# A change to a kernel

A Trainium2 kernel in raw Bass. Each change is traced through the code before it is run; then its result is given, and at the end why.

## The inputs

The reference program's inputs, by name, type and shape:

~~~text
x: float32 [3125, 128]
src: int32 [103125]
dst: int32 [103125]
edge_attr_64: float32 [103125, 64]
L0_gnn_W1: float32 [128, 128]
L0_gnn_b1: float32 [128]
L0_gnn_W2: float32 [128, 128]
L0_gnn_b2: float32 [128]
L1_gnn_W: float32 [128, 128]
L1_gnn_att: float32 [4, 32]
L2_gnn_gamma: float32 [128]
L2_gnn_beta: float32 [128]
L2_gnn_Wl: float32 [128, 256]
L2_gnn_bl: float32 [256]
L2_gnn_Wr: float32 [128, 256]
L2_gnn_br: float32 [256]
L2_gnn_att: float32 [2, 128]
L2_gnn_res_W: float32 [128, 128]
L2_gnn_bias: float32 [128]
L3_gnn_k2f_W: float32 [64, 128]
L3_gnn_Wi: float32 [128, 128]
L3_gnn_bi: float32 [128]
L3_gnn_Wj: float32 [128, 128]
L3_gnn_bj: float32 [128]
L3_gnn_res_int_W1: float32 [3, 128, 128]
L3_gnn_res_int_b1: float32 [3, 128]
L3_gnn_res_int_W2: float32 [3, 128, 128]
L3_gnn_res_int_b2: float32 [3, 128]
L3_gnn_dense_W: float32 [128, 128]
L3_gnn_dense_b: float32 [128]
L3_gnn_u: float32 [128]
L3_gnn_res_at_W1: float32 [2, 128, 128]
L3_gnn_res_at_b1: float32 [2, 128]
L3_gnn_res_at_W2: float32 [2, 128, 128]
L3_gnn_res_at_b2: float32 [2, 128]
~~~

## The kernel

This version passes the check below. Parts that the changes do not touch are left out, as marked.

~~~python
import math
from contextlib import ExitStack
import numpy as np
import concourse.bass as bass
from concourse import mybir
ALU = mybir.AluOpType
ACT = mybir.ActivationFunctionType
AX = mybir.AxisListType
F32 = mybir.dt.float32
I32 = mybir.dt.int32
BF16 = mybir.dt.bfloat16
FP16 = mybir.dt.float16
P = 128
F = 128
WIN = 20
PARTS = 3
WROWS = WIN * PARTS
HROWS = 64
SUB = 4
TILE = P * SUB
SENT = SUB - 1
RING = 4
DEEP = 6
# ... lines 24 to 28 left out
CHUNK = 512
# ... lines 30 to 33 left out
ADDS = 3
LN_EPS = 1e-5
HEADS1 = 4
HEADS2 = 2
STRIDE1 = WIN
STRIDE2 = 32
def ceil_div(a, b):
    return -(-a // b)
class Tile:
    def __init__(self, t, slot, rounds):
        self.t, self.slot, self.rounds = t, slot, rounds
        self.two = slot % 2
def over_tiles(eng, tiles, stages, head=1, ring=RING):
    full = tiles // ring
    def step(s_round, s_slot, static):
        for lag, stage in stages:
            slot = (s_slot - lag) % ring
            rounds = s_round if s_slot >= lag else s_round - 1
            t = rounds * ring + slot
            if not static or 0 <= t < tiles:
                stage(Tile(t, slot, rounds))
    for s in range(head * ring):
        step(s // ring, s % ring, True)
    with eng.Fori(head, full) as i:
        for s in range(ring):
            step(i, s, False)
    for s in range(full * ring, tiles + max(lag for lag, _ in stages)):
        step(s // ring, s % ring, True)
def wait_count(eng, sem, count):
    if not isinstance(count, int) or count > 0:
        eng.wait_ge(sem, count)
# ... lines 65 to 69 left out
        self.tiles = ins["src_flat"].shape[0]
        self.last_stage = ExitStack()
    def sb(self, name, shape, dt=F32):
        return self.ctx.enter_context(self.nc.sbuf_tensor(name, shape, dt))
class Heads:
    def __init__(self, k, layer, heads, stride, tiles):
        self.heads, self.stride, self.cells = heads, stride, heads * stride
# ... lines 77 to 87 left out
    def sem(self, name):
        s = self.ctx.enter_context(self.nc.semaphore(f"{self.name}_{name}"))
        self.sems.append(s)
        return s
# ... lines 92 to 118 left out
def load_everything(k):
    nc, ins = k.nc, k.ins
    B, T, N = k.blocks, k.tiles, k.n_nodes
    k.bank = [k.ctx.enter_context(nc.psum_tensor(f"bank{i}", [P, CHUNK], F32)) for i in range(BANKS)]
# ... lines 123 to 129 left out
    k.scores = k.partial[:, N:N + 4 * T * SUB]
# ... lines 131 to 133 left out
    k.cells = B * WIN
    nq = T * SUB
    k.src_low, k.src_high, k.cell = (k.scores[:, i * nq:(i + 1) * nq] for i in range(3))
    k.src_i = k.scores[:, 3 * nq:4 * nq].bitcast(I32)
# ... lines 138 to 140 left out
    k.first = k.sb("first", [P, T])
# ... lines 142 to 155 left out
    k.rows = k.wide[:, :, :].rearrange("p a n -> p (a n)")[:, 0:T * WIN]
    k.best = k.sb("best", [1, 2 * HEADS1])
# ... lines 158 to 160 left out
    k.soft2 = Heads(k, 2, HEADS2, STRIDE2, T)
# ... lines 162 to 165 left out
    k.iota_c = k.sb("iota_c", [P, k.cells], FP16)
# ... lines 167 to 195 left out
    more = room[:, 2 * SUB * 2 * F + TILE:].bitcast(BF16)
    k.more_windows = [more[:, i * 2 * F:(i + 1) * 2 * F] for i in range(2)]
    k.more_places = more[:, 4 * F:4 * F + TILE]
    k.counts = [a[:, :, :].rearrange("p a n -> p (a n)").bitcast(FP16)[:, 0:GROUP * k.cells].rearrange(
        "p (t c) -> p t c", c=k.cells) for a in (k.wide, k.fab)]
    k.cell_hot = [k.g[i][:, :, :].rearrange("p j f -> p (j f)").bitcast(FP16)[:, 0:SUB * k.cells].rearrange(
        "p (j c) -> p j c", c=k.cells) for i in range(RING)]
    k.low_hot = [k.zact[i % 2][:, i // 2, :].bitcast(FP16)[:, 0:TILE].rearrange("p (j n) -> p j n", n=P)
# ... lines 204 to 206 left out
    k.attr = [rows[:, 0:2 * P] for rows in k.edge_rows]
# ... lines 208 to 215 left out
    k.sums = [nc.dram_tensor(f"sums{j}", [N + P, F], F32).ap() for j in range(SENT)]
    k.all_counts = nc.dram_tensor("counts", [T, P, k.cells], FP16).ap()
# ... lines 218 to 221 left out
    matrices, rows, columns = (k.sb(name, [P, ins[name].shape[1]]) for name in ("matrices", "rows", "columns"))
    k.w = {}
    for packed, names in ((early_matrices, k.names["early_matrices"]), (early_rows, k.names["early_rows"]),
                          (matrices, k.names["matrices"]), (rows, k.names["rows"]), (columns, k.names["columns"])):
        at = 0
        for name, width in names:
            k.w[name] = packed[:, at:at + width]
            at += width
    k.twice = k.w["twice"]
    k.att1 = k.sb("att1", [F, HEADS1])
    one, two = k.soft1, k.soft2
    k.att_loads = [(columns[:, :], ins["columns"])]
    k.late_loads = [(early_matrices, ins["early_matrices"]),
                    (early_rows, ins["early_rows"].to_broadcast([P, ins["early_rows"].shape[1]])),
                    (matrices[:, :], ins["matrices"]),
                    (rows[:, :], ins["rows"].to_broadcast([P, ins["rows"].shape[1]]))]
# ... lines 238 to 242 left out
    with Stage(k, "setup") as st:
        loaded, made, flat = st.sem("loaded"), st.sem("made"), st.sem("flat")
        cast = st.sem("cast")
        with st.block() as block:
            @block.sync
            def _(sp):
                with nc.allow_non_contiguous_dma(reason="first destinations"):
# ... lines 250 to 253 left out
            def _(pool):
# ... lines 255 to 272 left out
                pool.memset(k.best[:, :], 0.0).then_inc(flat, 1)
# ... lines 274 to 293 left out
                pool.affine_select(out=two.own[:, :], in_=two.own[:, :], compare_op=ALU.is_ge, fill=0.0,
                                   base=0, pattern=[[-STRIDE2, HEADS2]], channel_multiplier=1).then_inc(flat, 1)
# ... lines 296 to 309 left out
                pool.affine_select(out=two.own[:, :], in_=two.own[:, :], compare_op=ALU.is_ge, fill=0.0,
                                   base=STRIDE2 - 1, pattern=[[STRIDE2, HEADS2]],
# ... lines 312 to 319 left out
            def _(dve):
# ... lines 321 to 325 left out
                for table in (two.place, two.own):
                    dve.tensor_copy(table[two.cells:2 * two.cells, :], table[0:two.cells, :])
# ... lines 328 to 338 left out
                dve.tensor_copy(k.first[:, :], k.first_i[:, :])
# ... lines 340 to 343 left out
def place_windows(k):
    nc, T = k.nc, k.tiles
    with Stage(k, "windows") as st:
        placed, local = st.sem("placed"), st.sem("local")
        with st.block() as block:
            @block.vector
            def _(dve):
                dve.tensor_scalar(k.base[:, :], k.first[:, :], k.win_off[:, 0:1], None, ALU.add).then_inc(placed, 1)
# ... lines 352 to 368 left out
class Locals:
    def __init__(self, st):
        self.placed, self.local, self.limited = st.sem("placed"), st.sem("local"), st.sem("limited")
        self.turned, self.copied, self.stored = st.sem("local_turned"), st.sem("local_copied"), st.sem("local_stored")
def place(k, dve, lo):
    dve.tensor_scalar(k.base[:, :], k.first[:, :], k.win_off[:, 0:1], None, ALU.add).then_inc(lo.placed, 1)
# ... lines 375 to 383 left out
    for b, at, n in local_blocks(k):
        pe.transpose(k.bank[b][0:n, 0:P], k.local[:, at:at + n], k.ident[:, :]).then_inc(lo.turned, 1)
def copy_locals(k, act, lo):
    for b, at, n in local_blocks(k):
        act.wait_ge(lo.turned, b + 1)
        act.copy(local_copies(k)[0:n, at:at + P], k.bank[b][0:n, 0:P]).then_inc(lo.copied, 1)
def store_locals(k, sp, lo):
    flat = k.local_rows.rearrange("t (j e) -> (t j) e", e=P)
    for b, at, n in local_blocks(k):
        sp.wait_ge(lo.copied, b + 1)
        sp.dma_start(flat[at:at + n, :], local_copies(k)[0:n, at:at + P]).then_inc(lo.stored, 16)
    sp.wait_ge(lo.stored, 16 * len(local_blocks(k)))
def choose_passes(k, n_edges):
# ... lines 397 to 399 left out
    with Stage(k, "choice") as st:
        counted, summed, step = st.sem("counted"), st.sem("summed"), st.sem("step")
        with st.block() as block:
            @block.vector
            def _(dve):
# ... lines 405 to 414 left out
                dve.tensor_scalar(k.first[:, :], k.first[:, :], k.small[:, 1:2], None, ALU.mult)
# ... lines 416 to 432 left out
class Rows:
    def __init__(self, weight, bias, table, parts):
        self.weight, self.bias, self.table, self.parts = weight, bias, table, parts
        self.width = weight.shape[1]
def project(k, name, src, jobs, clears=(), residual=None, late=(), fetch=()):
    J, cs = len(jobs), chunks(k.n_nodes)
    width = jobs[0].width
    per = CHUNK // width
    units = [(lo, min(lo + per, k.blocks)) for lo in range(0, k.blocks, per)]
    U, S = len(units), RING
# ... lines 443 to 449 left out
    def rows(u, i):
        n = columns(u)
        kept = held[:, u * CHUNK:u * CHUNK + n] if jobs[i].table is not None else flat(u % S)[:, 0:n]
        return kept.rearrange("p (b f) -> p b f", f=width)
# ... lines 454 to 461 left out
    with Stage(k, name) as st:
        ready, taken, cut1, cut2 = st.sem("ready"), st.sem("taken"), st.sem("cut1"), st.sem("cut2")
        rounded = [st.sem(f"rounded{c}") for c in range(PARTS)]
        stored, kept = [st.sem(f"stored{i}") for i in range(S)], st.sem("kept")
# ... lines 466 to 468 left out
        with st.block() as block:
# ... lines 470 to 485 left out
            def _(dve):
                for n in range(U + 2):
                    if n < U:
                        for i, job in enumerate(jobs):
                            dve.wait_ge(ready, n * J + i + 1)
                            if job.table is None:
                                wait_count(dve, cut1, n + 1 - S)
                            got = bank(n * J + i)[:, 0:columns(n)].rearrange("p (b f) -> p b f", f=width)
                            if job.bias is None:
                                dve.tensor_copy(rows(n, i), got).then_inc(taken, 1)
                            else:
                                dve.tensor_tensor(rows(n, i), got, job.bias.unsqueeze(1).to_broadcast(
# ... lines 498 to 512 left out
            def _(act):
                for n in range(U + 2):
                    if n < U:
                        act.wait_ge(taken, n * J + split + 1)
                        wait_count(act, stored[n % S], 16 * (n // S))
                        act.copy(piece(n)[:, :, 0, :], rows(n, split)).then_inc(rounded[0], 1)
# ... lines 519 to 530 left out
            def _(pool):
                for ap, value in clears:
                    pool.memset(ap, value).then_inc(pool_cleared, 1)
                for n in range(U):
                    pool.wait_ge(rounded[0], n + 1)
                    wait_count(pool, rounded[2], n + 1 - S)
                    pool.tensor_tensor(rest(n), rows(n, split), piece(n)[:, :, 0, :], ALU.subtract).then_inc(cut1, 1)
# ... lines 538 to 545 left out
            def _(sp):
                def store_rows(u):
                    lo, hi = units[u]
                    for i, job in enumerate(jobs):
                        if job.table is not None:
                            sp.wait_ge(taken, u * J + i + 1)
                            sp.dma_start(job.table[lo * P:hi * P, :].rearrange("(b p) f -> p b f", p=P),
                                         rows(u, i)).then_inc(kept, 16)
# ... lines 554 to 565 left out
                wait_count(sp, kept, 16 * U * sum(job.table is not None for job in jobs))
# ... lines 567 to 569 left out
def split_rows(k, name, rows, rest, parts, late=(), clears=()):
    width = rows.shape[1] // k.blocks
# ... lines 572 to 575 left out
    with Stage(k, name) as st:
        rounded, left = ([st.sem(f"rounded{c}") for c in range(PARTS)],
                         [st.sem(f"left{c}") for c in range(PARTS - 1)])
        with st.block() as block:
            @block.scalar
            def _(act):
                for g in range(G):
                    act.copy(cut(parts[0], g), cut(rows, g)).then_inc(rounded[0], 1)
# ... lines 584 to 588 left out
            def _(dve):
                for c in range(PARTS - 1):
                    for g in range(G):
# ... lines 592 to 594 left out
                        dve.tensor_tensor(cut(rest, g), cut(rows if c == 0 else rest, g), cut(parts[c], g),
                                          ALU.subtract).then_inc(left[c], 1)
            @block.sync
            def _(sp):
                for table, zeros, zeroed in clears:
                    sp.dma_start(table, zeros).then_inc(zeroed, 16)
                for landed, count in late:
                    sp.wait_ge(landed, count)
        st.sems.extend(landed for landed, count in late)
# ... lines 604 to 610 left out
    apart, both, spread_in, var, root, offset = (room[:, (6 + i) * B:(7 + i) * B] for i in range(6))
# ... lines 612 to 715 left out
                            mm = pe.transpose(k.bank[g][:, (b - at.start) * P:(b - at.start + 1) * P], dst[:, b, :],
                                              k.ident[:, :])
                        mm.then_inc(turned_ready, 1)
def gathered(k, slot, width):
    return k.g[slot][:, :, :].rearrange("p j f -> p (j f)")[:, 0:SUB * width].rearrange(
        "p (j f) -> p j f", f=width)
def gather(k, pool, table, g, gathers_begun, rows_loaded, t):
    pool.sem_inc(gathers_begun, 1)
    for j in range(SUB):
        mine = k.sources[:, t.t * SUB + j:t.t * SUB + j + 1]
        pool.indirect_dma_start(out=g[:, j, :], out_offset=None, in_=table,
                                in_offset=bass.IndirectOffsetOnAxis(ap=mine, axis=0)
                                ).then_inc(rows_loaded[t.slot][j], 16)
def gather_sems(st, ring=RING):
    rows_loaded = [[st.pool_dma_sem(f"rows_loaded{i}_{j}") for j in range(SUB)] for i in range(ring)]
    return st.sem("gathers_begun"), rows_loaded
def window_base(k, eng, t):
    return eng.value_load(k.base_i[0:1, bass.ds(t.t, 1)], min_val=0, max_val=k.n_nodes - WIN)
def repeated(k, one_pass, rows=False):
    reset_windows(k)
    with k.nc.Fori(0, k.passes):
        if not rows:
# ... lines 738 to 740 left out
def count_degrees(k):
# ... lines 742 to 744 left out
    held = k.acc[:, :, :].rearrange("p a n -> p (a n)").bitcast(FP16)
    more = k.h[:, :, :].rearrange("p b f -> p (b f)").bitcast(FP16)
    room = held.shape[1] // (T * SUB)
    same = [(held if w < room else more)[:, w % room * T * SUB:(w % room + 1) * T * SUB] for w in range(W)]
    spare = [k.g[i][:, :, :].rearrange("p j f -> p (j f)") for i in range(DEEP)]
    local = spare[0].bitcast(FP16)[:, 0:T * SUB]
    one = spare[0].bitcast(FP16)[:, T * SUB:T * SUB + 1]
# ... lines 752 to 754 left out
    per_low = spare[2].bitcast(FP16).shape[1] // P
    high_hot = spare[5].bitcast(FP16)[:, 0:items * B].rearrange("p (c n) -> p c n", n=B)
# ... lines 757 to 759 left out
    def low_hot(c, n):
        flat = spare[2 + c // per_low].bitcast(FP16)
        return flat[0:n, c % per_low * P:(c % per_low + 1) * P]
    def one_pass():
        with Stage(k, "deg") as st:
            placed, local_ready, same_ready = st.sem("placed"), st.sem("local_ready"), st.sem("same_ready")
            turned, taken, numbered, step = st.sem("turned"), st.sem("taken"), st.sem("numbered"), st.sem("step")
            group_tallied, copied = st.sem("group_tallied"), st.sem("copied")
            low_ready, high_ready, added = st.sem("low_ready"), st.sem("high_ready"), st.sem("added")
            with st.block() as block:
                @block.vector
                def _(dve):
                    dve.tensor_scalar(k.base[:, :], k.first[:, :], k.win_off[:, 0:1], None,
# ... lines 773 to 811 left out
                    for g, group in enumerate(groups):
                        dve.wait_ge(copied, len(halves) * (g + 1))
# ... lines 814 to 850 left out
                def _(act):
# ... lines 852 to 855 left out
                    for g, group in enumerate(groups):
                        act.wait_ge(group_tallied, g + 1)
                        for i, (at, n) in enumerate(halves):
                            mine = slice(i * W + group.start, i * W + group.stop)
                            act.copy(found[0:n, mine], k.bank[2 + g][0:n, mine]).then_inc(copied, 1)
# ... lines 861 to 863 left out
    with Stage(k, "roots") as st:
        rooted, att_masked = st.sem("rooted"), st.sem("att_masked")
        with st.block() as block:
            @block.vector
            def _(dve):
# ... lines 869 to 876 left out
                for h in range(HEADS2):
                    dve.tensor_copy(k.soft2.att[h][:, h * STRIDE2:h * STRIDE2 + WIN],
# ... lines 879 to 890 left out
def over_groups(eng, tiles, lags, body):
# ... lines 892 to 898 left out
    head = ceil_div(deepest + 2, 2)
    for g in range(2 * head):
        body(*[static(g - lag) for lag in lags])
    with eng.Fori(head, full // 2) as pair:
# ... lines 903 to 975 left out
def keep_block_sums(k, act, summed, added, kept, g):
    act.wait_ge(summed, g.g + 1)
    wait_count(act, added, g.t - GROUP)
    act.copy(kept_sums(k, g), k.bank[4 + g.par][:, 0:g.size * WIN]).then_inc(kept, 1)
def add_windows(k, pool, kept, adds_begun, added, g):
    pool.wait_ge(kept, g.g + 1)
# ... lines 982 to 984 left out
        for i, at in enumerate(window_bases(k, pool, g.t + lo, n)):
# ... lines 986 to 989 left out
def build_counts(k, parts):
    def one_pass():
        count_cells(k)
        with Stage(k, "build") as st:
            hot_ready, counted, evicted = st.sem("hot_ready"), st.sem("counted"), st.sem("evicted")
            summed, kept, adds_begun, added = st.sem("summed"), st.sem("kept"), st.sem("adds_begun"), st.sem("added")
            stored = [st.sem(f"stored{i}") for i in range(2)]
            away_ready, low_ready = st.sem("away_ready"), st.sem("low_ready")
            away = [buf[:, 0:P].bitcast(FP16) for buf in k.onehot_t[0:2]]
            with st.block() as block:
# ... lines 1000 to 1009 left out
                def _(pool):
                    def adds(now):
                        if now is not None:
                            add_windows(k, pool, kept, adds_begun, added, now)
# ... lines 1014 to 1016 left out
                def _(pe):
                    def counts_and_sums(now, past):
                        if past is not None:
                            wait_count(pe, kept, past.g - 1)
# ... lines 1021 to 1035 left out
                def _(act):
# ... lines 1037 to 1047 left out
                    def evict(now, past):
                        if past is not None:
                            keep_block_sums(k, act, summed, added, kept, past)
# ... lines 1051 to 1098 left out
def sum_counted(k, parts):
    def one_pass():
        T, again = k.tiles, k.counts[1][:, 0, :]
        with Stage(k, "counted") as st:
# ... lines 1103 to 1107 left out
            summed, kept, adds_begun, added = st.sem("summed"), st.sem("kept"), st.sem("adds_begun"), st.sem("added")
            thirds = [(i * GROUP // 3, (i + 1) * GROUP // 3) for i in range(3)]
            def first(now):
# ... lines 1111 to 1114 left out
            with st.block() as block:
                @block.sync
                def _(sp):
# ... lines 1118 to 1137 left out
                    def load(now):
                        if now is None:
                            return
                        if first(now):
# ... lines 1142 to 1149 left out
                def _(dve):
                    dve.tensor_scalar(k.base[:, :], k.first[:, :], k.win_off[:, 0:1], None, ALU.add).then_inc(placed, 1)
# ... lines 1152 to 1160 left out
                def _(pe):
# ... lines 1162 to 1165 left out
                    def sums(now):
# ... lines 1167 to 1169 left out
                        wait_count(pe, kept, now.g - 1)
                        for i, (lo, hi) in enumerate(thirds if first(now) else [(0, now.size)]):
                            if first(now) and i == 1:
                                pe.wait_ge(second_there, 1)
                            if first(now) and i == 2:
# ... lines 1175 to 1178 left out
                    over_groups(pe, k.tiles, (0,), sums)
                @block.scalar
                def _(act):
# ... lines 1182 to 1184 left out
                    def keep(now):
                        if now is not None:
                            keep_block_sums(k, act, summed, added, kept, now)
                    over_groups(act, k.tiles, (0,), keep)
                @block.gpsimd
                def _(pool):
                    pool.wait_ge(limited, 1)
                    def adds(now):
                        if now is not None:
                            add_windows(k, pool, kept, adds_begun, added, now)
                    over_groups(pool, k.tiles, (0,), adds)
                    pool.wait_ge(added, k.tiles)
    repeated(k, one_pass, rows=True)
def half_rounds(t):
    return t.rounds * 2 + (1 if t.slot >= 2 else 0)
def load_pair(k, sp, table, ends, pairs, windows, dst_loaded, win_loaded, pair):
    width = table.shape[2]
# ... lines 1202 to 1204 left out
    for i, at in enumerate(ends):
        slot = 2 * pair.slot + i
        sp.dma_start(windows[slot][0:WROWS, 0:width],
                     table[bass.ds(at, WIN), :, :].rearrange("n c f -> (n c) f")).then_inc(win_loaded[slot], 16)
def load_window(k, sp, table, at, dst_loaded, win_loaded, t):
    width = table.shape[2]
    sp.dma_start(k.dst_row[t.slot][0:HROWS, :],
                 k.local_rows[bass.ds(t.t, 1), :].to_broadcast([HROWS, TILE])).then_inc(dst_loaded[t.slot], 16)
    sp.dma_start(k.window[t.slot][0:WROWS, 0:width],
                 table[bass.ds(at, WIN), :, :].rearrange("n c f -> (n c) f")).then_inc(win_loaded[t.slot], 16)
# ... lines 1215 to 1217 left out
def scatter_filtered(k, table):
# ... lines 1219 to 1224 left out
    def one_pass():
        load_sources(k)
        with Stage(k, "filt") as st:
# ... lines 1228 to 1235 left out
            copied, msg_ready, same_ready = st.sem("copied"), st.sem("msg_ready"), st.sem("same_ready")
# ... lines 1237 to 1249 left out
            with st.block() as block:
                @block.sync
                def _(sp):
                    def loads(t):
# ... lines 1254 to 1256 left out
                        load_window(k, sp, table, at, dst_loaded, win_loaded, t)
# ... lines 1258 to 1266 left out
                    over_tiles(sp, k.tiles, [(0, loads)])
                @block.tensor
                def _(pe):
                    def rows(t):
                        pe.wait_ge(onehot_t_ready, t.t + 1)
                        pe.wait_ge(win_loaded[t.slot], (t.rounds + 1) * 16)
                        wait_count(pe, msg_ready, t.t)
                        pe.sem_inc(products_begun, 1)
                        for j in range(SUB):
                            mm = pe.matmul(rows_bank[:, j * F:(j + 1) * F],
                                           k.onehot_t[t.two][:, j * P:(j + 1) * P],
                                           k.window[t.slot][:, 0:F], start=True, stop=True)
                        mm.then_inc(rows_ready, 1)
                    def filters(t):
                        pe.wait_ge(attr_loaded[t.two], (half_rounds(t) + 1) * 16)
                        pe.wait_ge(copied, t.t + 1)
# ... lines 1283 to 1287 left out
                    def dense(t, c):
                        first = isinstance(t.t, int) and t.t == 0 and c == 0
                        for b in range(full):
                            pe.matmul(k.bank[b][:, :], k.split[t.two][:, c, :],
                                      k.source_hot[t.two][:, b * CHUNK:(b + 1) * CHUNK], start=first,
# ... lines 1293 to 1316 left out
                    over_tiles(pe, k.tiles, [(1, filters), (2, dense_front), (0, rows), (2, dense_back)])
                @block.scalar
                def _(act):
                    def copy_rows(t):
                        act.wait_ge(rows_ready, t.t + 1)
                        wait_count(act, msg_ready, t.t - 1)
                        act.copy(k.zact[t.two][:, 0, :], rows_bank[:, :]).then_inc(copied, 1)
# ... lines 1324 to 1336 left out
                    over_tiles(act, k.tiles, [(1, split), (0, copy_rows), (2, copy_out)])
                @block.vector
                def _(dve):
                    def onehots(t):
# ... lines 1341 to 1343 left out
                    def messages(t):
                        wait_count(dve, joined, t.t - 1)
                        dve.wait_ge(copied, t.t + 1)
# ... lines 1347 to 1391 left out
                    over_tiles(dve, k.tiles, [(1, messages), (0, onehots), (1, source_hots), (1, places),
# ... lines 1393 to 1401 left out
                def _(pool):
                    def scatter(t):
                        pool.wait_ge(out_ready, t.t + 1)
                        pool.wait_ge(row_ready, t.t + 1)
                        for j in range(SENT):
                            wait_count(pool, scattered[1 - t.two][j], (half_rounds(t) + t.two) * 16)
                            pool.sem_inc(begun, 1)
                            pool.indirect_dma_start(
                                out=k.sums[j], out_offset=bass.IndirectOffsetOnAxis(
# ... lines 1411 to 1413 left out
                    over_tiles(pool, k.tiles, [(2, scatter)])
# ... lines 1415 to 1417 left out
    repeated(k, one_pass, rows=True)
class Part:
    def __init__(self, k, g):
        self.g, self.first = g, g * 2 * DEEP
        self.size = min(2 * DEEP, k.tiles - self.first) if isinstance(g, int) else 2 * DEEP
# ... lines 1423 to 1425 left out
    def columns(self, table):
        return table[:, bass.ds(self.first, self.size)]
class RunningMerge:
    STEPS = 9
    def __init__(self, k, st):
        self.k, self.a, self.heads, self.cells = k, k.soft1, HEADS1, k.soft1.cells
        self.planes = k.partial[:, :].rearrange("p (z t n) -> p z t n", z=2, n=WIN)
        self.new, self.change = k.best[0:1, 0:HEADS1], k.best[0:1, HEADS1:2 * HEADS1]
# ... lines 1434 to 1447 left out
    def spread_best(self, pe, part, bank):
        pe.wait_ge(self.step, self.at(part, 4))
        return pe.matmul(bank[:, 320:320 + 2 * self.heads], self.k.ones[0:1, :], self.k.best[0:1, :], start=True,
# ... lines 1451 to 1473 left out
    def take_best(self, dve, bank):
        k, cells, heads = self.k, self.cells, self.heads
        best, change = bank[:, 320:320 + heads], bank[:, 320 + heads:320 + 2 * heads]
        dve.tensor_tensor(k.small[0:cells, 4:4 + heads], best[0:cells, :],
# ... lines 1478 to 1482 left out
        k, cells, heads = self.k, self.cells, self.heads
# ... lines 1484 to 1488 left out
    def spread_columns(self, dve, part):
        k, cells, n = self.k, self.cells, part.size
        dve.wait_ge(self.raised, part.g + 1)
        sums, factors = part.columns(k.weight_sum[0:cells, :]), part.columns(k.factor)
        place = self.a.place[:, :].unsqueeze(1).to_broadcast([cells, n, WIN])
        dve.tensor_tensor(sums, sums, factors, ALU.mult).then_inc(self.step, 1)
# ... lines 1495 to 1497 left out
        dve.tensor_tensor(k.sum_cells[:, 0:n * WIN].rearrange("p (t n) -> p t n", n=WIN),
                          sums.unsqueeze(2).to_broadcast([cells, n, WIN]), place, ALU.mult).then_inc(self.step, 1)
    def scale_piece(self, dve, part, i, bank):
        lo, hi = part.piece(i)
        tiles = bass.ds(part.first + lo, hi - lo)
# ... lines 1503 to 1506 left out
    def add_tiles(self, dve, part, lo, hi):
        k = self.k
        for i, at in zip(range(lo, hi), window_bases(k, dve, part.first + lo, hi - lo)):
            wait_count(dve, self.added, part.first + i)
            w = k.acc[:, :, bass.ds(at, WIN)]
            dve.tensor_tensor(w, w, self.planes[:, :, bass.ds(part.first + i, 1), :].rearrange("p z t n -> p z (t n)"),
                              ALU.add).then_inc(self.added, 1)
    def raise_change(self, act, part):
        k, cells, heads = self.k, self.cells, self.heads
# ... lines 1516 to 1520 left out
    def rescale(self, act, part, i):
        k, half = self.k, self.k.n_nodes // 2
        act.wait_ge(self.raised, part.g + 1)
        wait_count(act, self.added, part.first)
        lo = i % 2 * half
        lanes, factor = (slice(0, P), k.small[:, 1:2]) if i < 2 else (slice(0, self.heads), k.small[0:self.heads, 2:3])
        sums = k.acc[lanes, i // 2, lo:lo + half]
        act.mul(sums, sums, factor).then_inc(self.rescaled, 1)
# ... lines 1529 to 1593 left out
    def tail_reads(self, dve, kept):
# ... lines 1595 to 1612 left out
        dve.wait_ge(self.added, last.first)
        dve.tensor_scalar(k.acc[:, 0, :], k.acc[:, 0, :], k.small[:, 1:2], None, ALU.mult).then_inc(self.rescaled, 1)
        dve.wait_ge(kept, k.tiles)
# ... lines 1616 to 1627 left out
def attend(k, name, a, table, table_dst):
    gat = a.zs > 1
    width = F * a.zs
    cells, heads, stride = a.cells, a.heads, a.stride
    ring, held = (DEEP + 2, DEEP + 2) if gat else (2 * DEEP, DEEP)
    pairs = [pair[:, :] for pair in k.dst_pair] + ([k.more_pair] if gat else [])
    windows = [window[:, :] for window in k.window] + (k.more_windows if gat else [])
    places = [hot[:, :] for hot in k.onehot_t] + [k.more_places if gat else k.zact[0][:, 1, :].bitcast(BF16)[:, 0:TILE]]
    def rows(t):
        if gat:
            return (k.g + k.more_g)[t.slot]
        both = k.g[t.slot // 2][:, :, :].rearrange("p j f -> p (j f)")
        return both[:, t.slot % 2 * TILE:(t.slot % 2 + 1) * TILE].rearrange("p (j f) -> p j f", f=F)
# ... lines 1641 to 1647 left out
    def held_rounds(t):
        return t.rounds * (ring // held) + t.slot // held
    def lanes(t):
        first = t.two * cells if gat else 0
        return slice(first, first + cells)
    def z_bank(t, h):
        return k.bank[h * 2 + t.two]
# ... lines 1655 to 1671 stand in the diff
        return k.raised[t.two][lanes(t), :]
    with Stage(k, name) as st:
        gathers_begun, rows_loaded = gather_sems(st, ring)
# ... lines 1675 to 1677 left out
        onehot_t_ready, z_ready, slope_ready, act_ready = (st.sem("onehot_t_ready"), st.sem("z_ready"),
                                                           st.sem("slope_ready"), st.sem("act_ready"))
        score_ready, top_found, top_ready = st.sem("score_ready"), st.sem("top_found"), st.sem("top_ready")
        raised_ready, turned, weight_ready = st.sem("raised_ready"), st.sem("turned"), st.sem("weight_ready")
        sums_ready, kept = st.sem("sums_ready"), st.sem("kept")
        copied, sums_turned = st.sem("copied"), st.sem("sums_turned")
        cells_ready, top_turned, top_kept, best = (st.sem("cells_ready"), st.sem("top_turned"),
                                                   st.sem("top_kept"), st.sem("best"))
        lo = Locals(st)
        merge = None if gat else RunningMerge(k, st)
        with st.block() as block:
            @block.sync
            def _(sp):
# ... lines 1691 to 1697 left out
                over_tiles(sp, k.tiles // 2, [(0, loads)], head=2, ring=held // 2)
            @block.gpsimd
            def _(pool):
                for n in range(k.tiles):
                    t = Tile(n, n % ring, n // ring)
                    wait_count(pool, sums_ready, n + 1 - ring)
                    gather(k, pool, table, rows(t), gathers_begun, rows_loaded, t)
            @block.tensor
            def _(pe):
                turn_locals(k, pe, lo)
                def features(t):
                    pe.wait_ge(win_loaded[t.slot % held], (held_rounds(t) + 1) * 16)
                    pe.wait_ge(onehot_t_ready, t.t + 1)
                    wait_count(pe, act_ready, t.t - 1)
                    g = rows(t)
                    for j in range(SUB):
                        pe.wait_ge(rows_loaded[t.slot][j], (t.rounds + 1) * 16)
# ... lines 1715 to 1723 left out
                def scores(t):
                    wait_count(pe, raised_ready, t.t - 1)
                    pe.sem_inc(scores_begun, 1)
                    pe.matmul(score_bank(t), a.far[:, :], place_hot(t)[0:HROWS, :], start=True, stop=gat,
                              skip_group_check=gat)
                    pe.wait_ge(act_ready, t.t + 1)
                    if gat:
                        for h in range(heads):
                            mm = pe.matmul(score_bank(t)[own_cells(h), :], a.att[h][:, own_cells(h)],
                                           k.zact[t.two][:, h, :], start=False, stop=True, skip_group_check=True)
                    else:
                        mm = pe.matmul(score_bank(t), a.att[0][:, :], k.zact[t.two][:, 0, :], start=False, stop=True)
# ... lines 1736 to 1742 stand in the diff
                    for j in range(SUB):
                        mm = pe.transpose(weight_bank(t)[:, j * cells:(j + 1) * cells],
                                          raised(t)[:, j * P:(j + 1) * P], k.ident[lanes(t), lanes(t)])
# ... lines 1746 to 1759 stand in the diff
                    if gat:
                        for j in range(SUB):
                            for h in range(heads):
# ... lines 1763 to 1765 left out
                        for j in range(SUB):
                            mm = pe.matmul(sum_bank(t), g[:, j, :], weights(t)[:, j, :], start=(j == 0),
                                           stop=(j == SUB - 1))
# ... lines 1769 to 1780 stand in the diff
                    merge.tail_turns(pe)
            @block.scalar
            def _(act):
                copy_locals(k, act, lo)
                def activate(t):
                    act.wait_ge(z_ready, t.t + 1)
                    wait_count(act, score_ready, t.t - 1)
                    if gat:
# ... lines 1789 to 1792 left out
                def raise_scores(t):
# ... lines 1794 to 1797 left out
                def copy_sums(t):
                    act.wait_ge(sums_ready, t.t + 1)
                    wait_count(act, sums_turned, t.t - 1)
                    act.copy(k.tile_rows[t.two][:, :], sum_bank(t)).then_inc(copied, 1)
                def keep_sums(t):
# ... lines 1803 to 1807 left out
                            sum_bank(t)[h * c:(h + 1) * c, h * stride:h * stride + WIN])
                    m.then_inc(kept, 1)
                def merge_steps(t):
                    merge.beside_keeping(act, t)
                if gat:
                    over_tiles(act, k.tiles, [(3, raise_scores), (1, activate), (5, copy_sums)], ring=ring)
                else:
                    over_tiles(act, k.tiles, [(3, raise_scores), (1, activate), (5, keep_sums),
                                              (5, merge_steps)], head=3, ring=ring)
                    merge.tail_raise(act)
            @block.vector
            def _(dve):
                place(k, dve, lo)
                dve.wait_ge(lo.limited, 1)
                if merge:
                    dve.wait_ge(lo.turned, len(local_blocks(k)))
                    dve.memset(k.partial[:, k.tiles * WIN:2 * k.tiles * WIN], 0.0)
                def onehots(t):
# ... lines 1826 to 1828 left out
                def leaky(t):
# ... lines 1830 to 1834 left out
                def tops(t):
# ... lines 1836 to 1841 left out
                    if gat:
# ... lines 1843 to 1847 left out
                def edge_weights(t):
                    dve.wait_ge(turned, t.t + 1)
                    if merge:
                        if t.slot == 9 and (not isinstance(t.rounds, int) or t.rounds > 0):
                            dve.wait_ge(kept, t.rounds * ring)
                        merge.read_turn(dve, t, merge_bank(t))
                    wait_count(dve, sums_ready, t.t - 1)
                    dve.tensor_copy(k.edge_rows[t.two][:, 0:SUB * cells], weight_bank(t)).then_inc(weight_ready, 1)
                    if merge:
                        merge.behind_turn(dve, t)
                def best_of_nodes(t):
                    at = window_base(k, dve, t)
                    dve.wait_ge(top_turned, t.t + 1)
                    dve.tensor_copy(k.rows[0:heads, bass.ds(t.t * WIN, WIN)], top_bank(t)).then_inc(top_kept, 1)
                    wait_count(dve, best, t.t)
                    m = k.node_top[:, bass.ds(at, WIN)]
                    dve.tensor_tensor(m, m, top_bank(t), ALU.max).then_inc(best, 1)
                def keep_sums(t):
                    dve.wait_ge(sums_turned, t.t + 1)
                    dve.tensor_copy(a.partial[:, :, bass.ds(t.t, 1), :].rearrange("p z t n -> p z (t n)"),
# ... lines 1868 to 1874 stand in the diff
                    merge.tail_reads(dve, kept)
def scale_columns(k, dve, a, out, columns, g):
    n = g.size
    return dve.tensor_tensor(out[0:a.lanes, 0:n * WIN].rearrange("p (t n) -> p t n", n=WIN),
                             columns[0:a.lanes, bass.ds(g.t, n)].unsqueeze(2).to_broadcast([a.lanes, n, WIN]),
                             a.place[:, :].unsqueeze(1).to_broadcast([a.lanes, n, WIN]), ALU.mult)
def tiles_of(flat, g):
    return flat[:, bass.ds(g.t * WIN, g.size * WIN)]
def merge_gat(k):
    a, heads, cells = k.soft2, HEADS2, k.soft2.cells
    flat = k.rows[0:heads, :]
    half = GROUP // 2
    with Stage(k, "gatm") as st:
# ... lines 1888 to 1899 left out
        def lower_and_add(eng, now, past, first, last, lowered, add):
            lo, hi = own_tiles(now, first, last)
            size = 0 if past is None else past.size
            share = MERGED // 2
            for b in range(0, GROUP // MERGED):
# ... lines 1905 to 1907 left out
                tops = window_bases(k, eng, now.t + lowers.start, len(lowers)) if lowers else []
                for i in range(MERGED):
                    if i < len(adds):
                        add(adds[i], ends[i])
                    if i % 2 == 0 and i // 2 < len(lowers):
                        m = lower(eng, now, lowers[i // 2], tops[i // 2])
# ... lines 1914 to 1917 left out
        with st.block() as block:
# ... lines 1919 to 1970 left out
            def _(pool):
                def rows(now, past):
                    if past is not None:
                        pool.wait_ge(rows_ready, past.g + 1)
                    def add(i, at):
                        wait_count(pool, rows_added, past.t + i)
                        z = k.node_sum[:, bass.ds(at, WIN)]
                        pool.tensor_tensor(z, z, kept_rows(past)[:, i * WIN:(i + 1) * WIN],
                                           ALU.add).then_inc(rows_added, 1)
                    lower_and_add(pool, now, past, half, GROUP, lowered[1], add)
                over_groups(pool, k.tiles, (0, 2), rows)
                pool.wait_ge(rows_added, k.tiles)
def divide_additive(k):
    B, heads, c = k.blocks, HEADS1, F // HEADS1
# ... lines 1985 to 2029 left out
    B, heads = k.blocks, HEADS2
# ... lines 2031 to 2093 left out
def gcn_layer(k):
# ... lines 2095 to 2102 left out
    clears = [(table[0:N, :].rearrange("(b p) f -> p b f", p=P), zeros.unsqueeze(1).to_broadcast([P, B, F]), k.zeroed)
              for table in k.sums] + [(table[N:N + P, :], zeros, k.zeroed) for table in k.sums]
# ... lines 2105 to 2110 left out
def first_convolution(k, parts):
    units = [(lo // P, hi // P) for lo, hi in chunks(k.n_nodes)]
    U = len(units)
    rows, room, sums = k.wide[:, 0, :], k.wide[:, 1, :], k.acc[:, 0, :]
# ... lines 2115 to 2120 left out
    with Stage(k, "conv1") as st:
# ... lines 2122 to 2124 left out
        left, kept = [st.sem(f"left{c}") for c in range(PARTS - 1)], st.sem("kept")
        with st.block() as block:
            @block.tensor
            def _(pe):
                def products(u):
                    wait_count(pe, shifted, u + 1 - 4)
                    for i, b in enumerate(range(*units[u])):
                        mm = pe.matmul(product_bank(u)[:, i * P:(i + 1) * P], sums[:, b * P:(b + 1) * P],
                                       k.w["L0_gnn_W1"][:, :], start=True, stop=True)
                    mm.then_inc(product_ready, 1)
                def turns(u):
                    pe.wait_ge(scaled, u + 1)
                    wait_count(pe, kept, u + 1 - 4)
                    for i, b in enumerate(range(*units[u])):
                        mm = pe.transpose(turned_bank(u)[:, i * P:(i + 1) * P], rows[:, b * P:(b + 1) * P],
# ... lines 2140 to 2147 left out
            def _(dve):
# ... lines 2149 to 2156 left out
                def scale(u):
                    dve.wait_ge(shifted, u + 1)
                    lo, hi = units[u]
                    dve.scalar_tensor_tensor(
                        out=columns(rows, u).rearrange("p (b f) -> p b f", f=F),
# ... lines 2162 to 2168 left out
            def _(act):
                def keep(u):
                    act.wait_ge(turned, u + 1)
                    act.copy(columns(sums, u), turned_bank(u)[:, 0:(units[u][1] - units[u][0]) * P]).then_inc(kept, 1)
                for n in range(U + 3):
                    if n < U:
                        act.wait_ge(scaled, n + 1)
                        act.copy(columns(parts[0], n), columns(rows, n)).then_inc(rounded[0], 1)
# ... lines 2177 to 2184 left out
            def _(pool):
                for n in range(U + 1):
                    if n < U:
                        pool.wait_ge(rounded[0], n + 1)
                        pool.tensor_tensor(columns(room, n), columns(rows, n), columns(parts[0], n),
# ... lines 2190 to 2199 left out
def second_convolution(k):
# ... lines 2201 to 2204 left out
    logits, sums = k.wide[:, 0, :].rearrange("p (b f) -> p b f", f=F), k.acc[:, 0, :]
    top, total, inverse = k.stat, k.stat2, k.inverse[:, 0:k.blocks]
    with Stage(k, "conv2") as st:
# ... lines 2208 to 2210 left out
        with st.block() as block:
            @block.tensor
            def _(pe):
                for u, (lo, hi) in enumerate(units):
                    for b in range(lo, hi):
                        mm = pe.matmul(k.bank[u][:, (b - lo) * P:(b - lo + 1) * P], sums[:, b * P:(b + 1) * P],
# ... lines 2217 to 2269 left out
def additive_layer(k):
# ... lines 2271 to 2275 left out
    repeated(k, one_pass, rows=True)
    divide_additive(k)
def gat_layer(k):
# ... lines 2279 to 2287 left out
    def one_pass():
        attend(k, "gat", k.soft2, k.table2, k.parts2)
        merge_gat(k)
    repeated(k, one_pass, rows=True)
# ... lines 2292 to 2340 left out
def ssp_chain(k, name, layers, soft, shifted):
# ... lines 2342 to 2345 left out
    kept = [last is None or last.residual is not None for last in lasts]
    of_rows = [sum(kept[:i]) * C for i in range(len(layers) + 1)]
    by_pool = [kept[n // C] and n % C % 2 == 1 for n in range(len(steps))]
# ... lines 2349 to 2356 left out
    with Stage(k, name) as st:
# ... lines 2358 to 2360 left out
        with st.block() as block:
# ... lines 2362 to 2393 left out
            def _(dve):
                def cap(n, layer, lo, hi):
                    wait_count(dve, ready, n + 1 - C)
                    if kept[n // C]:
# ... lines 2398 to 2423 left out
                dve.wait_ge(scaled, 2 + len(layers) - sum(kept))
# ... lines 2425 to 2431 left out
def load_sources(k):
# ... lines 2433 to 2435 left out
    k.earlier = k.fb[:, 0:SENT * P].rearrange("p (j e) -> p j e", e=P)
    N = k.n_nodes
# ... lines 2438 to 2562 left out
def kernel(**inputs):
# ... lines 2564 to 2571 left out
    blocks, tiles = ceil_div(n, P), ceil_div(n_edges, 2 * TILE) * 2
# ... lines 2573 to 2611 left out
    ins = {name: nc.dram_tensor(f"in_{name}", a.shape, _mybir.dt.from_np(a.dtype), kind="ExternalInput").ap()
# ... lines 2613 to 2617 left out
~~~

## The check

Each version is built for the chip and then run in the instruction-level simulator with its race detector on. The run must end, and the outputs must be finite and agree with the reference within bounds. A version can fail by a data race, a semaphore race, a deadlock, NaN or inf, wrong values, a read of memory that it has not written, or a refusal by the build. The simulator fills memory that was never written with NaN and refuses most reads of bytes that still belong to an earlier tile. The race detector takes semaphore waits and drains, with what follows from them, as order. Queue order serves between TensorE's matmuls and transposes, except in the row-tile case below; on another engine it does not order a compute instruction's write after an earlier compute instruction's read, whatever the distance. It also counts as data races, when nothing orders them, two engines on one PSUM bank and 32-partition quadrant, reads included; two matmuls from different row tiles of one tiling mode into one bank and quadrant; and two Pool instructions in which different Q7 cores both read or both write the same 16 partitions, the cores being counted from each operand's start partition. A wait on an engine's compute instruction covers its earlier compute instructions. Most reads of SBUF or PSUM bytes last written under another tensor's name are refused, padding included.

## Change 1, to the kernel above

~~~diff
--- before.py
+++ after.py
@@ -1655,17 +1655,22 @@
     def score_bank(t):
         return k.bank[4 if gat else 2 + t.two][lanes(t), :]
     def weight_bank(t):
-        return k.bank[5 if gat else 4 + t.two][:, 0:SUB * cells]
+        if gat:
+            return k.bank[5][:, t.two * SUB * cells:(t.two + 1) * SUB * cells]
+        return k.bank[4 + t.two][:, 0:SUB * cells]
     def merge_bank(t):
         return k.bank[4 + t.two][:, :]
     def sum_bank(t):
-        return k.bank[6][0:cells, 0:F] if gat else k.bank[6 + t.two][:, 0:cells]
+        if gat:
+            return k.bank[6][0:cells, t.two * F:(t.two + 1) * F]
+        return k.bank[6 + t.two][:, 0:cells]
     def turned_bank(t):
-        return k.bank[7][:, 0:cells]
+        return k.bank[7][:, t.two * cells:(t.two + 1) * cells]
     def own_cells(h):
         return slice(h * stride, (h + 1) * stride)
     def top_bank(t):
-        return k.bank[6][cells:cells + heads, 0:WIN]
+        first = cells + t.two * STRIDE2
+        return k.bank[6][first:first + heads, 0:WIN]
     def weights(t):
         return k.edge_rows[t.two][:, 0:SUB * cells].rearrange("p (j c) -> p j c", c=cells)
     def raised(t):
@@ -1736,7 +1741,7 @@
                     mm.then_inc(score_ready, 1)
                 def turn(t):
                     pe.wait_ge(raised_ready, t.t + 1)
-                    wait_count(pe, weight_ready, t.t if gat else t.t - 1)
+                    wait_count(pe, weight_ready, t.t - 1)
                     pe.sem_inc(turns_begun, 1)
                     if merge:
                         merge.beside_turn(pe, t, merge_bank(t))
@@ -1746,14 +1751,14 @@
                     mm.then_inc(turned, 1)
                 def turn_top(t):
                     pe.wait_ge(cells_ready, t.t + 1)
-                    wait_count(pe, best, t.t)
-                    wait_count(pe, top_kept, t.t)
+                    wait_count(pe, best, t.t - 1)
+                    wait_count(pe, top_kept, t.t - 1)
                     pe.sem_inc(turns_begun, 1)
                     pe.matmul(top_bank(t), a.own[lanes(t), :], k.top_cells[lanes(t), :], start=True,
                               stop=True).then_inc(top_turned, 1)
                 def sums(t):
                     pe.wait_ge(weight_ready, t.t + 1)
-                    wait_count(pe, copied if gat else kept, t.t if gat else t.t - 1)
+                    wait_count(pe, copied if gat else kept, t.t - 1)
                     if merge:
                         merge.finish_spreads(pe, t)
                     g = rows(t)
@@ -1769,12 +1774,12 @@
                     mm.then_inc(sums_ready, 1)
                 def turn_sums(t):
                     pe.wait_ge(copied, t.t + 1)
-                    wait_count(pe, kept, t.t)
+                    wait_count(pe, kept, t.t - 1)
                     pe.sem_inc(turns_begun, 1)
                     pe.transpose(turned_bank(t), k.tile_rows[t.two][:, :],
                                  k.ident[0:cells, 0:cells]).then_inc(sums_turned, 1)
                 if gat:
-                    over_tiles(pe, k.tiles, [(3, scores), (1, features), (6, turn_sums), (4, turn_top), (4, turn),
+                    over_tiles(pe, k.tiles, [(3, scores), (1, features), (7, turn_sums), (4, turn_top), (4, turn),
                                              (5, sums)], ring=ring)
                 else:
                     over_tiles(pe, k.tiles, [(3, scores), (1, features), (4, turn), (5, sums)], head=3, ring=ring)
@@ -1868,7 +1873,7 @@
                                     turned_bank(t).rearrange(
                                         "p (z c) -> p z c", z=heads)[:, :, 0:WIN]).then_inc(kept, 1)
                 if gat:
-                    over_tiles(dve, k.tiles, [(3, tops), (0, onehots), (6, keep_sums), (1, leaky),
+                    over_tiles(dve, k.tiles, [(3, tops), (0, onehots), (7, keep_sums), (1, leaky),
                                               (4, best_of_nodes), (4, edge_weights)], ring=ring)
                 else:
                     over_tiles(dve, k.tiles, [(0, onehots), (3, tops), (4, edge_weights)], head=3, ring=ring)
~~~

### Trace

1. The hunks, in order.
- `weight_bank`: gat moves from bank 5 columns 0:256 to columns `t.two * 256` onward (cells = 2 * 32 = 64, SUB = 4).
- `sum_bank`: gat, bank 6 partitions 0:64, columns 0:128 or 128:256.
- `turned_bank`: bank 7, columns 0:64 or 64:128.
- `top_bank`: bank 6, partitions 64:66 or 96:98, columns 0:20.
- `turn`: waits `weight_ready` at t-1 instead of t for gat.
- `turn_top`: `best` and `top_kept` at t-1 instead of t.
- `sums`: `copied` at t-1 instead of t for gat.
- `turn_sums`: `kept` at t-1 instead of t.
- PE and DVE lists: lag of `turn_sums` and of `keep_sums` goes from 6 to 7, ring = DEEP + 2 = 8.

2. Sizes and operands. Bank 5 now ends at column 512, exactly one 2 KiB bank. Bank 6 partitions 96:98 lie inside 128, and output start 96 is a legal column tile. Bank 7 uses 128 of 512 columns. Nothing is out of bounds. The non-gat returns are unchanged: bank `4 + t.two` and `6 + t.two`. In the non-gat pass the waits also come out as before, since the old expressions gave t-1 there.

3. Lag 7 with ring 8. In round 1 of the hardware loop, slot 0 gives slot (0-7) % 8 = 1 and round 0, hence t = 1; slot 7 gives t = 8. The static head gives t = 0 at step 7. The tail runs to tiles + 7, so the last tile is served on both engines. The index arithmetic holds.

4. Does the new lag make a cycle? At step s, PE runs `scores(s-3)`, `features(s-1)`, `turn_sums(s-7)`, `turn_top(s-4)`, `turn(s-4)`, `sums(s-5)`. ACT runs `copy_sums(s-5)` last, with `wait_count(act, sums_turned, t.t - 1)` = s-6, met by `turn_sums(s-7)` in PE step s. That needs `copied` >= s-6, from `copy_sums(s-7)` in ACT step s-2. Ahead of it on PE, `scores(s-3)` needs `act_ready` s-2, from DVE step s-2, and `raised_ready` s-4. DVE `keep_sums(s-7)` needs `sums_turned` s-6, PE step s, whose printed predecessors need `onehot_t_ready` s, from DVE step s-1. `edge_weights(s-4)` needs `sums_ready` s-5, PE step s-1. No cycle appears in the printed waits.

5. `top_bank`: can PE write tile t while DVE reads tile t-1? For t = 1, PE writes partitions 96:98 and DVE `best_of_nodes(0)` reads 64:66. These are different quadrants of bank 6, and the Trainium skill's PSUM page says different quadrants of one bank may be accessed at once. Tile 2 returns to 64:66 after `best` >= 1 and `top_kept` >= 1, which cover tile 0's two reads. The row tiles alternate too (`lanes(t)` is 0:64 or 64:128), but the neighbouring outputs fall in different quadrants. `sum_bank` occupies quadrants 0 and 1, away from both. This pair closes.

6. `weight_bank`: is the same true of bank 5? Here the split is by columns only. The transposes turn [64, 128] into [128, 64], so all four quadrants are written for either parity. DVE reads it through `dve.tensor_copy(k.edge_rows[t.two][:, 0:SUB * cells], weight_bank(t))`, also on 128 partitions. So `turn(1)` writes bank 5 columns 256:512 and `edge_weights(0)` reads bank 5 columns 0:256, in the same quadrants. The Trainium skill (PSUM) states that a collision is by bank and quadrant, and that disjoint columns still collide.

7. Does any wait still order `edge_weights(0)` before `turn(1)`? `turn(1)` is in PE step 5. Its own wait is `weight_ready` 0, which `wait_count` drops. Its `raised_ready` >= 2 comes from ACT `raise_scores(1)`.
- DVE order is `tops(s-3)`, `onehots(s)`, `keep_sums(s-7)`, `leaky(s-1)`, `best_of_nodes(s-4)`, `edge_weights(s-4)`. `edge_weights(0)` ends DVE step 4.
- `tops(1)`, `onehots(4)` and `leaky(3)` are earlier in that same step, so a wait on them does not cover `edge_weights(0)`.
- PE step 5 before `turn(1)`: `scores(2)` waits `raised_ready` 1 and `act_ready` 3; `features(4)` waits `onehot_t_ready` 5 and `act_ready` 3; `turn_top(1)` waits `cells_ready` 2 and `best`, `top_kept` 0.
- `sums(0)`, which waits `weight_ready` 1, comes last in PE step 5, after `turn(1)`.
The bodies of `tops`, `raise_scores` and `leaky` are partly left out, but they concern tiles whose stages stand before `edge_weights(0)` in DVE order. None of them gives a printed edge from it.

8. A middle trip, t = 20, at PE step 24: `weight_ready` >= 19 covers `edge_weights(18)`. The last PE `sums` before it is `sums(18)` in step 23, again `weight_ready` >= 19. `edge_weights(19)` needs 20 and stays free. `turned` >= 20 releases it from `turn(19)`, and PE can proceed to `turn(20)` while it reads. The pair recurs for every tile.

9. `sum_bank`: `sums(1)` writes bank 6 partitions 0:64, columns 128:256, with `copied` wait 0. ACT `copy_sums(0)` reads the same two quadrants, columns 0:128. `sums(1)` is in PE step 6; it waits `weight_ready` 2, whose DVE source `edge_weights(1)` waits `turned` 2 and `sums_ready` 0. ACT `copy_sums(0)` closes ACT step 5, while `raise_scores(1)` is in ACT step 4 and `act_ready` 4 for `features(5)` is `leaky(3)` in DVE step 4, after `activate(3)` in ACT step 4. Nothing covers the read. A second conflict.

10. `turned_bank`: `turn_sums(1)` waits `kept` 0 and `copied` 2, in PE step 8. DVE `keep_sums(0)` reads bank 7 in DVE step 7. `features(7)` in PE step 8 waits `onehot_t_ready` 8, from `onehots(7)`, which stands just before `keep_sums(0)` in DVE step 7. `sums(2)`, in PE step 7, waits `weight_ready` 3, from DVE step 6. This read too is uncovered, in all four quadrants.

11. Could a start flag spoil values instead? Each sum group begins and ends inside one `sums` call, and start clears bits, not data, so the other column half keeps its finished numbers. Values survive apart from the collision.

12. Weighing: the column halves remove overlap of bytes, while the loosened waits leave PE writing a bank that DVE or ACT may still read in the same quadrants. Only `top_bank` changes quadrant. The first met is bank 5, `turn(1)` against `edge_weights(0)`; banks 6 and 7 follow. No deadlock or build fault precedes it in the printed lines. The forecast is a data race by PSUM bank conflict in the gat stage.

Verdict before the run: it fails with a data race (chance of passing: 4 in 100).

### Result

The version failed with a data race.

~~~text
PsumBankConflict: PSUM bank conflict (core 0): PE WRITE(bank5) and the earlier PE WRITE(bank5) both use PSUM bank 5, partitions 0-31, and nothing orders them: the earlier instruction is PE instruction #6028 and engine PE is only synchronized with PE instructions through #6013. PSUM collision: two Tensor Engine matmuls from different row tiles (stationary operands at SBUF partitions 0 and 64, tiling mode 64x128) write the same PSUM bank quadrant (partitions 0-127 and 0-127) without ordering. The PE array runs different row tiles of one tiling mode concurrently; on trn2 this is NRT error 1004 (PSUM_COLLISION) at 4 or more fp32 columns per matmul and silently wrong sums at 1-2 columns.
Prior Instruction I-23018 :  PE Matmult out=[dt.float32@bank5_set+192:[[512, 128], [1, 64]]] in=[dt.float32@ident_set:[[128, 64], [1, 64]], dt.float32@msg0_set+384:[[512, 64], [1, 128]]] start_tensor_calc=True stop_tensor_calc=True is_transpose=True tile_size=(64, 128) tile_position=(0, 0)  update:S[gat_turned]++1
Current Instruction I-23047 :  PE Matmult out=[dt.float32@bank5_set+256:[[512, 128], [1, 64]]] in=[dt.float32@ident_set+8256:[[128, 64], [1, 64]], dt.float32@msg1_set+32768:[[512, 64], [1, 128]]] start_tensor_calc=True stop_tensor_calc=True is_transpose=True tile_size=(64, 128) tile_position=(64, 0) 
~~~

## Why change 1 failed

Another version passed the same check. Against the failing version (the hunks that bear on the fault; 7 others are left out):

~~~diff
--- before.py
+++ after.py
@@ -1655,22 +1661,17 @@
     def score_bank(t):
         return k.bank[4 if gat else 2 + t.two][lanes(t), :]
     def weight_bank(t):
-        if gat:
-            return k.bank[5][:, t.two * SUB * cells:(t.two + 1) * SUB * cells]
-        return k.bank[4 + t.two][:, 0:SUB * cells]
+        return k.bank[5 if gat else 4 + t.two][:, 0:SUB * cells]
     def merge_bank(t):
         return k.bank[4 + t.two][:, :]
     def sum_bank(t):
-        if gat:
-            return k.bank[6][0:cells, t.two * F:(t.two + 1) * F]
-        return k.bank[6 + t.two][:, 0:cells]
+        return k.bank[6][0:cells, 0:F] if gat else k.bank[6 + t.two][:, 0:cells]
     def turned_bank(t):
-        return k.bank[7][:, t.two * cells:(t.two + 1) * cells]
+        return k.bank[7][:, 0:cells]
     def own_cells(h):
         return slice(h * stride, (h + 1) * stride)
     def top_bank(t):
-        first = cells + t.two * STRIDE2
-        return k.bank[6][first:first + heads, 0:WIN]
+        return k.bank[6][cells:cells + heads, 0:WIN]
     def weights(t):
         return k.edge_rows[t.two][:, 0:SUB * cells].rearrange("p (j c) -> p j c", c=cells)
     def raised(t):
@@ -1741,7 +1743,7 @@
                     mm.then_inc(score_ready, 1)
                 def turn(t):
                     pe.wait_ge(raised_ready, t.t + 1)
-                    wait_count(pe, weight_ready, t.t - 1)
+                    wait_count(pe, weight_ready, t.t if gat else t.t - 1)
                     pe.sem_inc(turns_begun, 1)
                     if merge:
                         merge.beside_turn(pe, t, merge_bank(t))
@@ -1751,14 +1753,14 @@
                     mm.then_inc(turned, 1)
                 def turn_top(t):
                     pe.wait_ge(cells_ready, t.t + 1)
-                    wait_count(pe, best, t.t - 1)
-                    wait_count(pe, top_kept, t.t - 1)
+                    wait_count(pe, best, t.t)
+                    wait_count(pe, top_kept, t.t)
                     pe.sem_inc(turns_begun, 1)
                     pe.matmul(top_bank(t), a.own[lanes(t), :], k.top_cells[lanes(t), :], start=True,
                               stop=True).then_inc(top_turned, 1)
                 def sums(t):
                     pe.wait_ge(weight_ready, t.t + 1)
-                    wait_count(pe, copied if gat else kept, t.t - 1)
+                    wait_count(pe, copied if gat else kept, t.t if gat else t.t - 1)
                     if merge:
                         merge.finish_spreads(pe, t)
                     g = rows(t)
@@ -1774,15 +1776,15 @@
                     mm.then_inc(sums_ready, 1)
                 def turn_sums(t):
                     pe.wait_ge(copied, t.t + 1)
-                    wait_count(pe, kept, t.t - 1)
+                    wait_count(pe, kept, t.t)
                     pe.sem_inc(turns_begun, 1)
                     pe.transpose(turned_bank(t), k.tile_rows[t.two][:, :],
                                  k.ident[0:cells, 0:cells]).then_inc(sums_turned, 1)
                 if gat:
-                    over_tiles(pe, k.tiles, [(3, scores), (1, features), (7, turn_sums), (4, turn_top), (4, turn),
+                    over_tiles(pe, k.tiles, [(3, scores), (1, features), (6, turn_sums), (4, turn_top), (4, turn),
                                              (5, sums)], ring=ring)
                 else:
-                    over_tiles(pe, k.tiles, [(3, scores), (1, features), (4, turn), (5, sums)], head=3, ring=ring)
+                    over_tiles(pe, k.tiles, [(3, scores), (1, features), (5, turn), (7, sums)], head=3, ring=ring)
                     merge.tail_turns(pe)
             @block.scalar
             def _(act):
~~~

The message reports two PE writes to bank 5. The split in `weight_bank` gives even tiles columns 0 to 255 and odd tiles 256 to 511, still on all 128 partitions. `lanes(t)` alternates the transpose's 64 stationary rows between partitions 0 and 64. I-23018, at +192, is an even tile's j = 3. I-23047, at +256, is an odd tile's j = 0, with `tile_position=(64, 0)`. The tiles are likely 0 and 1.

The passing kernel's `wait_count(pe, weight_ready, t.t if gat else t.t - 1)` makes `turn(1)` wait for `edge_weights(0)`, which waits for `turned` 1. That chain orders the two writes. With `t.t - 1` the wait for tile 1 is zero and is dropped, so PE is known synchronized only through #6013, short of #6028.

The deciding rule is in the message and in the Trainium skill's PSUM page: different row tiles of one tiling mode need software ordering within one bank and quadrant, and disjoint columns do not help. Restoring `t.t` for gat cures it; restoring the single column range undoes the split.

At 64 columns an overlap raises error 1004. Whether this pair overlaps in time, with other PE work between, was not run. The same dropped wait also lets PE write while VectorE reads bank 5, which the PSUM page makes a collision too.

The trace in hindsight. The forecast was right, but the named pair was another one: `turn(1)` against the VectorE read in `edge_weights(0)`, not PE against PE. Steps 6 and 7 decided it, and they found the lines responsible, the column split and the loosened `weight_ready` wait. Step 5 noticed that row tiles alternate, but that test was never applied to bank 5.

Step 12 is false in "The first met is bank 5, `turn(1)` against `edge_weights(0)`": the reported pair is an even tile's transpose at row 0 and an odd tile's at row 64.

Steps 7 and 9 rest partly on left-out bodies, and step 11 on the left-out gat matmuls. The second faults, banks 6 and 7, were not reached by the run. The passing version has neither, since `copied` and `kept` are again awaited at `t.t`.

To carry over. When a bank is split by columns and its wait loosened, check the successive TensorE writes against each other as well as against the reader: if the stationary operand's start partition alternates between row tiles of one tiling mode, writes to one bank and quadrant need a wait or an explicit drain between them.
